# A change to a kernel

A Trainium2 kernel in raw Bass. Each change is traced through the code before it is run; then its result is given, and at the end why.

## The inputs

From the reference program:

~~~python
kernel_name = 'mk_seq_preln_d1_jaxref_r8_aaf74a'
_drawn_inputs = setup_inputs
def setup_inputs(seed: int=0):
    np.random.seed(seed)
    _w = jnp.asarray
    def _L0_attn_setup():
        import jax, jax.numpy as jnp
        import numpy as np
        import math
        N_HEADS, D_HEAD, D_MODEL = (16, 64, 128)
        B, S = (4, 256)
        NEG_MASK = -100000.0
        key = jax.random.key(seed)
        ks = jax.random.split(key, 9)
        bound = math.sqrt(6.0 / (D_MODEL + D_HEAD))
        def w(k):
            return jax.random.uniform(k, (N_HEADS, D_MODEL, D_HEAD), jnp.float32, -bound, bound)
        return {'x': jax.random.normal(ks[0], (B, S, D_MODEL), jnp.float32), 'Q_w': w(ks[1]), 'Q_b': jnp.zeros((N_HEADS, D_HEAD), jnp.float32), 'K_w': w(ks[2]), 'K_b': jnp.zeros((N_HEADS, D_HEAD), jnp.float32), 'V_w': w(ks[3]), 'V_b': jnp.zeros((N_HEADS, D_HEAD), jnp.float32), 'O_w': jax.random.uniform(ks[4], (N_HEADS, D_HEAD, D_MODEL), jnp.float32, -bound, bound), 'O_b': jnp.zeros((D_MODEL,), jnp.float32)}
    _L0_attn_in = _L0_attn_setup()
    def _L0_ffn_setup():
        import jax, jax.numpy as jnp
        import numpy as np
        E = 8
        H = 128
        D = 128
        TOP_K = 2
        key = jax.random.key(seed)
        k0, k1, k2, k3 = jax.random.split(key, 4)
        x = jax.random.normal(k0, (1, 256, H), dtype=jnp.float32)
        router_w = jax.random.normal(k1, (E, H), dtype=jnp.float32) * (1.0 / np.sqrt(H))
        up_proj = jax.random.normal(k2, (E, H, 2 * D), dtype=jnp.float32) * (1.0 / np.sqrt(H))
        down_proj = jax.random.normal(k3, (E, D, H), dtype=jnp.float32) * (1.0 / np.sqrt(D))
        return {'x': x, 'router_w': router_w, 'up_proj': up_proj, 'down_proj': down_proj}
    _L0_ffn_in = _L0_ffn_setup()
    _d = {'L0_attn_x': _L0_attn_in['x'], 'L0_attn_Q_w': _L0_attn_in['Q_w'], 'L0_attn_Q_b': _L0_attn_in['Q_b'], 'L0_attn_K_w': _L0_attn_in['K_w'], 'L0_attn_K_b': _L0_attn_in['K_b'], 'L0_attn_V_w': _L0_attn_in['V_w'], 'L0_attn_V_b': _L0_attn_in['V_b'], 'L0_attn_O_w': _L0_attn_in['O_w'], 'L0_attn_O_b': _L0_attn_in['O_b'], 'L0_ffn_router_w': _L0_ffn_in['router_w'], 'L0_ffn_up_proj': _L0_ffn_in['up_proj'], 'L0_ffn_down_proj': _L0_ffn_in['down_proj']}
    _x0 = _d['L0_attn_x']
    _d['L0_attn_x'] = jax.random.normal(jax.random.fold_in(jax.random.key(seed), 1), (4, 512, 128), dtype=_x0.dtype)
    del _x0
    return _d
def setup_inputs(seed=0):
    import zlib
    import numpy as np
    out = dict(_drawn_inputs(seed))
    spreads = {'L0_attn_Q_b': (0.0, 0.1),
     'L0_attn_K_b': (0.0, 0.1),
     'L0_attn_V_b': (0.0, 0.1),
     'L0_attn_O_b': (0.0, 0.1)}
    factors = {}
    for name, (base, spread) in spreads.items():
        noise = np.random.default_rng([zlib.crc32(name.encode()), seed]).standard_normal(out[name].shape)
        drawn = base * np.exp(spread * noise) if base else spread * noise
        out[name] = jnp.asarray(drawn.astype(out[name].dtype))
    for name, factor in factors.items():
        out[name] = (out[name] * factor).astype(out[name].dtype)
    return out
~~~

## The kernel

This version passes the check below. Parts that the changes do not touch are left out, as marked.

~~~python
from contextlib import ExitStack
import concourse.bass as bass
from concourse import mybir
F32 = mybir.dt.float32
F16 = mybir.dt.float16
BF16 = mybir.dt.bfloat16
ALU = mybir.AluOpType
ACT = mybir.ActivationFunctionType
AX_X = mybir.AxisListType.X
P = 128
WS = 16.0
EPS = 1e-5
NEG = -1e30
def build(nc, x, Q_w, Q_b, K_w, K_b, V_w, V_b, O_w, O_b, router_w, up_proj, down_proj, out):
    B, S, D = x.shape
    H, _, DH = Q_w.shape
    E, _, D2 = up_proj.shape
    assert D == P and 2 * DH == P and S == 4 * P and D2 == 2 * P and B == 4
    QT = S // P
    TILES = B * QT
    PAIRS = H // 2
    STEPS = PAIRS * B
    SC = WS * WS * DH ** 0.5
    VW = DH + 1
    VAL, MAX, ROW, EXP, ATT, STORE = 2, 2, 3, 4, 5, 6
    x_t = x.rearrange("b (t p) d -> p (b t) d", p=P)
    out_t = out.rearrange("b (t p) d -> p (b t) d", p=P)
    with ExitStack() as ctx:
        def sem(name):
            return ctx.enter_context(nc.semaphore(name))
        ARENA = 53000
        arena = ctx.enter_context(nc.sbuf_tensor("arena", [P, ARENA], F32))
        at = [0]
# ... lines 34 to 38 left out
        def f32(a, *shape):
            n = 1
            for k in shape:
                n *= k
            v = arena[:, a:a + n]
            return v if len(shape) == 1 else v.rearrange(*names(shape), **sizes(shape))
# ... lines 45 to 55 left out
        identf = f32(cut(P), P)
        mask = f16(cut(S // 2), S, dt=BF16)
        cols = f32(cut(32), 4, PAIRS)
        routh = f16(cut(E // 2), E)
        routl = f16(cut(E // 2), E)
        stats = f32(cut(TILES * 6), TILES, 6)
        mv = f32(cut(TILES * 2), TILES, 2)
        rstd = f32(cut(TILES), TILES)
        xTh = f16(cut(TILES * P // 2), TILES * P)
        xTl = f16(cut(TILES * P // 2), TILES * P)
        wqh, wql, wkh, wkl, wvh, wvl = (f16(cut(H * DH // 2), PAIRS, P) for _ in range(6))
# ... lines 67 to 70 left out
        ATh = f16(at_at, PAIRS, B, S)
        ATl = f16(at_at + PAIRS * TILES * P // 2, PAIRS, B, S)
        stack_at = cut(4 * 2 * 4 * S // 2)
        KLO, KHI, QHL, QSH = range(4)
        stack = f16(stack_at, 4, 4, 2, S)
        src_at = cut(2 * 4 * S // 2)
# ... lines 77 to 87 left out
        bias = f32(cut(4), 3)
        An = f32(cut(S), QT, P)
        xraw = f32(at_at, TILES, P)
        wraw = [f32(at_at + TILES * P + i * H * DH, PAIRS, P) for i in range(3)]
        xn = f32(at_at + TILES * P + 3 * H * DH, TILES, P)
        small = f32(at_at + 2 * TILES * P + 3 * H * DH, P)
        raw2 = f32(later_at, 4 * 1024)
        oraw = raw2[:, 0:PAIRS * P]
        upraw = raw2[:, 1024:1024 + E * D2]
        dnraw = raw2[:, 3072:3072 + E * P]
        w2_at = later_at + 4096
# ... lines 99 to 109 stand in the diff
        hl = f16(ph_at + 4 * S // 2, 4, S)
# ... lines 111 to 117 stand in the diff
        st_b = bank[2:4]
        sn_b = bank[4:6]
        o_b = bank[6:8]
        x_in = [sem(f"x_in{b}") for b in range(B)]
        w_in = [sem(f"w_in{i}") for i in range(3)]
        small_in = sem("small_in")
        ident_done, const_done = sem("ident_done"), sem("const_done")
        stat_done, ln_done = sem("stat_done"), sem("ln_done")
        sd_done, rs_done = sem("sd_done"), sem("rs_done")
        xt_mm, xh_done, xl_done = sem("xt_mm"), sem("xh_done"), sem("xl_done")
        cols_mm, cols_done = sem("cols_mm"), sem("cols_done")
        wh_done, wl_done = sem("wh_done"), sem("wl_done")
# ... lines 130 to 132 left out
        dup_done = [sem("dup_done0"), sem("dup_done1")]
        shift_in = [sem("shift_in0"), sem("shift_in1")]
        sn_mm, max_done, mt_mm, mrow_done = sem("sn_mm"), sem("max_done"), sem("mt_mm"), sem("mrow_done")
        st_mm, exp_done, tri_done = sem("st_mm"), sem("exp_done"), sem("tri_done")
        pha_done, phd_done, pl_done = sem("pha_done"), sem("phd_done"), sem("pl_done")
        av_mm, rec_done, norm_done = sem("av_mm"), sem("rec_done"), sem("norm_done")
        at_mm, ath_done, atl_done = sem("at_mm"), sem("ath_done"), sem("atl_done")
# ... lines 140 to 145 stand in the diff
        rout_mm, chain, gexp_in, gexp_done, gate_done = (
            sem("rout_mm"), sem("chain"), sem("gexp_in"), sem("gexp_done"), sem("gate_done"))
        up_mm, sil_done, h_done, hh_done, hl_done = (
            sem("up_mm"), sem("sil_done"), sem("h_done"), sem("hh_done"), sem("hl_done"))
        dn_mm, acc_done, out_done = sem("dn_mm"), sem("acc_done"), sem("out_done")
# ... lines 151 to 156 left out
        def wait(eng, s, value):
            if not isinstance(value, int) or value > 0:
                eng.wait_ge(s, value)
        def live(n):
            k, c = n
            return not isinstance(k, int) or 0 <= B * k + c < STEPS
        def minus(n, d):
            return (n[0], n[1] - d)
        def where(n):
            k, c = n
            return k + c // B, c % B
        def pipeline(eng, step, between=None):
            for c in range(STORE):
                if between:
                    between(c)
                step((0, c))
            with eng.Fori(1, PAIRS - 1) as k:
# ... lines 174 to 182 stand in the diff
                    step((e, c))
            for c in range(lag):
                step((E, c))
# ... lines 186 to 188 left out
        PH_ACT = [0, 1, 2, 4]
        def ph_wait(eng, n, u):
            if u in PH_ACT:
                eng.wait_ge(pha_done, count(n, len(PH_ACT), PH_ACT.index(u) + 1))
            else:
                rest = [w for w in range(5) if w not in PH_ACT]
# ... lines 195 to 203 left out
        def _(sp):
            def load_x(b):
                sp.dma_start(xraw[:, QT * b:QT * b + QT, :], x_t[:, QT * b:QT * b + QT, :]).then_inc(x_in[b], 16)
            def load_w(i):
                sp.dma_start(wraw[i].rearrange("p a (h d) -> p (a h) d", h=2),
# ... lines 209 to 220 stand in the diff
            def step(s):
                m = minus(s, ROW)
                if live(m):
                    sp.wait_ge(mrow_done, count(m, 1, 1))
                    sp.dma_start(stack[DH:DH + 1, m[1] % 4, QSH, :, :].rearrange("p h (t q) -> p (h t) q", t=QT),
                                 mrow[0:8, m[1] % 2, :]).then_inc(shift_in[m[1] % 2], 16)
                if live(s):
                    r, p = s[1] % 4, s[1] % 2
                    if isinstance(s[0], int):
                        sp.wait_ge(lo_done, count(s, 2, 2))
                    wait(sp, st_mm, count(s, 5, -15))
                    for h in range(2):
                        own = slice(DH * h, DH * h + DH)
# ... lines 234 to 248 stand in the diff
            sp.wait_ge(out_done, 16 * B)
        @block.gpsimd
        def _(pool):
# ... lines 252 to 254 left out
            g.memset(identf, 0.0).then_inc(ident_done, 1)
# ... lines 256 to 266 left out
            for kind in (KLO, QSH):
                g.memset(arena[DH:P, stack_at:stack_at + 8 * 2 * S].rearrange("p (r k n) -> p r k n", r=4, k=4)[:, :, kind, :],
                         0.0).then_inc(ident_done, 1)
            pool.wait_ge(ident_done, 8)
            for h in range(2):
                g.memset(stack[DH:DH + 1, :, KLO, h, :], SC).then_inc(ident_done, 1)
# ... lines 273 to 278 stand in the diff
                    pool.wait_ge(exp_done, count(m, 5, w + 1))
                if live(n):
                    if u == 0:
                        wait(pool, av_mm, count(n, 2, -2))
                    ph_wait(pool, n, u)
                    g.tensor_tensor(Pl[:, n[1] % 2, u, :], P32[:, (5 * n[1] + u) % 4, :], Ph[:, n[1] % 2, u, :],
                                    ALU.subtract).then_inc(pl_done, 1)
                if live(m):
# ... lines 287 to 293 left out
                    g.affine_select(out=v, in_=v, compare_op=ALU.is_ge, fill=0.0, base=0, pattern=pattern,
                                    channel_multiplier=-1).then_inc(tri_done, 1)
            def step(s):
                m, n = minus(s, EXP), minus(s, EXP + 1)
                low_then_tri((n, 3), (m, 0))
                low_then_tri((n, 4), (m, 1))
# ... lines 300 to 308 stand in the diff
                    wait(pool, dn_mm, count(n, 1, -3))
                    g.tensor_tensor(hl[:, n[1] % 4, :], h32[:, n[1] % 2, :], hh[:, n[1] % 4, :],
                                    ALU.subtract).then_inc(hl_done, 1)
            for c in range(B):
                moe((0, c))
            with pool.Fori(1, E) as e:
                for c in range(B):
                    moe((e, c))
        @block.scalar
        def _(act):
            a = nc.scalar
# ... lines 320 to 353 stand in the diff
                wait(act, pl_done, count(m, 5, u - 3))
                a.activation(P32[:, idx % 4, :], st_b[idx % 2][:, :], ACT.Exp, scale=1.0 / SC).then_inc(exp_done, 1)
            def high(m, u):
                idx = 5 * m[1] + u
                if u == PH_ACT[0]:
                    wait(act, av_mm, count(m, 2, -2))
                act.wait_ge(tri_done, count(m, 5, u + 1))
                a.activation(Ph[:, m[1] % 2, u, :], P32[:, idx % 4, :], ACT.Identity).then_inc(pha_done, 1)
            def step(s):
# ... lines 363 to 393 left out
                if live(t):
                    a.activation(ATh[:, k, b, :], proj_b[1][:, :], ACT.Identity,
                                 bias=bias[:, 2:3]).then_inc(ath_done, 1)
# ... lines 397 to 401 left out
            def halves_high(s, i):
                r = s[1] % 2
                if s[1] % B == 0 and i == 0:
                    act.wait_ge(qkbias_done, where(s)[0] + 1)
                act.wait_ge(proj_mm, count(s, 2, i + 1))
                if i == 0:
                    wait(act, dup_done[r], halfcount(s, 96, 0))
                a.activation(halves[:, r, (2, 1)[i], :], proj_b[i][:, :], ACT.Identity,
# ... lines 410 to 425 stand in the diff
                a.activation(sil[:, n[1] % 2, :], bank[n[1] % 2][:, :], ACT.Silu, scale=1.0 / WS).then_inc(sil_done, 1)
            def hhigh(n):
                act.wait_ge(h_done, count(n, 1, 1))
                wait(act, dn_mm, count(n, 1, -3))
                a.activation(hh[:, n[1] % 4, :], h32[:, n[1] % 2, :], ACT.Identity).then_inc(hh_done, 1)
            def moe(n):
                if live(n):
                    silu(n)
# ... lines 434 to 440 stand in the diff
            links = [0]
            def link(ins):
# ... lines 443 to 492 stand in the diff
                    wait(dve, mt_mm, count(m, 1, -1))
                dve.wait_ge(sn_mm, count(m, 5, g + 1))
                idx = 5 * m[1] + g
                wait(dve, max_done, count(m, 8, ([0] + SN_CUM)[g]))
                v.memset(dummy[:, 3:4], 0.0)
                for h, i, first in SN[g]:
# ... lines 499 to 507 left out
            def halves_low(s, i):
                hi, lo = ((2, 3), (1, 0))[i]
# ... lines 510 to 515 left out
            def step(s):
# ... lines 517 to 561 left out
                if live(t):
                    dve.wait_ge(ath_done, count(t, 1, 1))
                    v.scalar_tensor_tensor(ATl[:, k0(t), t[1] % B, :], proj_b[1][:, :], bias[:, 2:3],
                                           ATh[:, k0(t), t[1] % B, :], ALU.add, ALU.subtract).then_inc(atl_done, 1)
                if live(w):
                    maxima(w, 4)
            def k0(n):
# ... lines 569 to 630 stand in the diff
                    wait(dve, hl_done, count(n, 1, -1))
                    dve.wait_ge(sil_done, count(n, 1, 1))
                    v.tensor_tensor(h32[:, n[1] % 2, :], bank[2 + n[1] % 2][:, :], sil[:, n[1] % 2, :],
                                    ALU.mult).then_inc(h_done, 1)
                m = minus(n, 2)
                if live(m):
                    e, b = where(m)
                    dve.wait_ge(dn_mm, count(m, 1, 1))
# ... lines 639 to 648 stand in the diff
                pe.matmul(dst, ah, bh, start=first, stop=False)
                pe.matmul(dst, ah, bl, start=False, stop=False)
                return pe.matmul(dst, al, bh, start=False, stop=last)
            def x_transposed(b):
                pe.wait_ge(ln_done, QT * (b + 1))
                for t in range(QT):
                    mm = pe.transpose(bank[XT_BANK[b]][:, P * t:P * t + P], xn[:, QT * b + t, :], identf)
                mm.then_inc(xt_mm, 1)
            pe.wait_ge(ident_done, 3)
# ... lines 658 to 669 stand in the diff
                    wait(pe, vl_done, count(s, 1, -VAL))
                else:
                    wait(pe, atl_done, count(s, 1, -STORE))
                if i == 0:
                    wait(pe, lo_done, count(s, 2, -1))
                else:
                    wait(pe, lo_done, count(s, 2, 0))
                if isinstance(s[0], int) and s[0] == 0:
                    pe.wait_ge(xl_done, b + 1)
                    pe.wait_ge(wl_done, i + 1)
                rows = slice(S * b, S * b + S)
                wh, wl = ((wqh, wql), (wkh, wkl))[i]
                three(proj_b[i][:, :], wh[:, k, :], wl[:, k, :], xTh[:, rows], xTl[:, rows]).then_inc(proj_mm, 1)
            def values(v):
                k, b = where(v)
                s = (v[0], v[1] + VAL)
# ... lines 686 to 692 stand in the diff
                mm.then_inc(v_mm, 1)
            def scores_t(m, u):
# ... lines 695 to 697 left out
                wait(pe, exp_done, count(m, 5, u - 1))
                for h, j, first in ST[u]:
                    keys, rows = slice(P * j, P * j + P), slice(P * j, S)
                    dst = st_b[idx % 2][:, first:first + S - P * j]
                    st = stack[:, r, :, h]
                    pe.matmul(dst, st[:, KHI, keys], st[:, QHL, rows], start=True, stop=False)
                    mm = pe.matmul(dst, st[:, KLO, keys], st[:, QSH, rows], start=False, stop=True)
                mm.then_inc(st_mm, 1)
            def scores_n(m, g):
                idx, r = 5 * m[1] + g, m[1] % 4
                if g == 0:
                    pe.wait_ge(dup_done[m[1] % 2], halfcount(m, 96, 96))
                if g == 1:
                    wait(pe, mrow_done, count(m, 1, 0))
                wait(pe, max_done, count(m, 8, ([-2, 0] + SN_CUM)[g]))
                for h, i, first in SN[g]:
                    st = stack[:, r, :, h]
                    mm = pe.matmul(sn_b[idx % 2][:, first:first + P * (i + 1)], st[:, QHL, P * i:P * i + P],
                                   st[:, KHI, 0:P * (i + 1)], start=True, stop=True)
                mm.then_inc(sn_mm, 1)
            def attend(m, h):
# ... lines 719 to 721 left out
                for i in range(QT):
                    dst = o_b[h][:, VW * i:VW * i + VW]
                    for j in range(i + 1):
                        vh, vl = Vh[:, m[1] % 4, j, h, :], Vl[:, m[1] % 4, j, h, :]
                        ph, pl = p_block(Ph, m, h, j, i), p_block(Pl, m, h, j, i)
                        pe.matmul(dst, ph, vh, start=(j == 0), stop=False)
                        pe.matmul(dst[:, 0:DH], ph, vl, start=False, stop=False)
                        mm = pe.matmul(dst, pl, vh, start=False, stop=(j == i))
# ... lines 730 to 742 stand in the diff
                    scores_n(w, 1)
                if live(s):
# ... lines 745 to 750 stand in the diff
                    scores_n(w, 2)
                if live(m):
                    scores_t(m, 2)
                if live(t):
                    pe.wait_ge(norm_done, count(t, 2, 2))
                    wait(pe, lo_done, count(s, 2, 2) if live(s) else 2 * STEPS)
                    wait(pe, atl_done, count(t, 1, 0))
# ... lines 758 to 763 stand in the diff
                    scores_t(m, 3)
                if live(a):
                    attend(a, 0)
                if live(w):
# ... lines 768 to 803 stand in the diff
                    three(bank[2 * i + n[1] % 2][:, :], uph[:, e, cs], upl[:, e, cs],
                          xTh[:, rows], xTl[:, rows]).then_inc(up_mm, 1)
            def down(m):
                e, b = where(m)
                pe.wait_ge(hl_done, count(m, 1, 1))
# ... lines 809 to 815 stand in the diff
                if live(n):
                    up(n)
                m = minus(n, 2)
# ... lines 819 to 826 stand in the diff
def kernel(**inputs):
    import numpy as _np
# ... lines 829 to 844 left out
~~~

## The check

Each version is built for the chip and then run in the instruction-level simulator with its race detector on. The run must end, and the outputs must be finite and agree with the reference within bounds. A version can fail by a data race, a semaphore race, a deadlock, NaN or inf, wrong values, a read of memory that it has not written, or a refusal by the build. The simulator fills memory that was never written with NaN and refuses most reads of bytes that still belong to an earlier tile.

## Change 1, to the kernel above

~~~diff
--- before.py
+++ after.py
@@ -99,11 +99,10 @@
         oh, ol = (f16(w2_at + i * 512, PAIRS, P) for i in range(2))
         uph, upl = (f16(w2_at + 1024 + i * 1024, E, D2) for i in range(2))
         dnh, dnl = (f16(w2_at + 3072 + i * 512, E, P) for i in range(2))
-        x1 = f32(stack_at + 4096 + P, TILES, P)
+        x1 = f32(stack_at + 2048 + P, TILES, P)
         xn2 = f32(src_at, TILES, P)
         xres = f32(stack_at, TILES, P)
         obb = f32(stack_at + 2048, P)
-        xob = f32(stack_at + 2048 + P, TILES, P)
         sil = f32(p32_at, 2, S)
         h32 = f32(p32_at + 2 * S, 2, S)
         hh = f16(ph_at, 4, S)
@@ -111,7 +110,9 @@
         gl_at = ph_at + 4 * S
         G = [f32(gl_at + i * TILES * E, TILES, E) for i in range(8)]
         g1 = [f32(gl_at + 8 * TILES * E + i * TILES, TILES) for i in range(4)]
-        assert gl_at + 8 * TILES * E + 4 * TILES < at[0] and stack_at + 3 * TILES * P + P <= src_at
+        assert gl_at + 8 * TILES * E + 4 * TILES < at[0] and stack_at + 2 * TILES * P + P <= src_at
+        OUT_BANK = [0, 4, 0, 4]
+        X2_BANK = [2, 3, 6, 7]
         XT_BANK = [6, 7, 2, 3]
         bank = [ctx.enter_context(nc.psum_tensor(f"bank{i}", [P, 512], F32)) for i in range(8)]
         proj_b = bank[0:2]
@@ -140,6 +141,7 @@
         x2_in, w2_in = sem("x2_in"), [sem(f"w2_in{i}") for i in range(3)]
         w2h_done, w2l_done = sem("w2h_done"), sem("w2l_done")
         xob_done = sem("xob_done")
+        wvs_done, wvl_done = sem("wvs_done"), sem("wvl_done")
         o_mm, x1_done = sem("o_mm"), sem("x1_done")
         stat2_done, sd2_done, rs2_done, ln2_done = sem("stat2_done"), sem("sd2_done"), sem("rs2_done"), sem("ln2_done")
         x2t_mm, x2h_done, x2l_done = sem("x2t_mm"), sem("x2h_done"), sem("x2l_done")
@@ -174,9 +176,13 @@
                 for c in range(STORE - B, STORE):
                     step((k, c))
             for c in range(STORE - B, STORE + B):
+                if between:
+                    between(B * (PAIRS - 1) + c)
                 step((PAIRS - 1, c))
-        def pipeline_moe(eng, step, lag):
+        def pipeline_moe(eng, step, lag, between=None):
             for c in range(B):
+                if between:
+                    between(c)
                 step((0, c))
             with eng.Fori(1, E) as e:
                 for c in range(B):
@@ -209,12 +215,12 @@
                              (Q_w, K_w, V_w)[i].rearrange("h m d -> m h d")).then_inc(w_in[i], 16)
             load_x(0)
             load_w(0)
+            load_w(1)
+            load_x(1)
             sp.dma_start(small[0:8, :], Q_b.rearrange("(a h) d -> a (h d)", h=2)).then_inc(small_in, 16)
             sp.dma_start(small[8:16, :], K_b.rearrange("(a h) d -> a (h d)", h=2)).then_inc(small_in, 16)
             sp.dma_start(small[16:24, :], V_b.rearrange("(a h) d -> a (h d)", h=2)).then_inc(small_in, 16)
             sp.dma_start(small[24:32, :], router_w).then_inc(small_in, 16)
-            load_x(1)
-            load_w(1)
             load_x(2)
             load_x(3)
             load_w(2)
@@ -234,15 +240,25 @@
                         sp.dma_start(stack[0:DH, r, 0:3, h, :], halves[own, p, 0:3, :]).then_inc(dup_done[p], 16)
                         sp.dma_start(stack[0:DH, r, QSH, h, :], halves[own, p, 2, :]).then_inc(dup_done[p], 16)
                         sp.dma_start(stack[DH:P, r, 1:3, h, :], halves[own, p, 1:4:2, :]).then_inc(dup_done[p], 16)
+            def prepare(c):
+                if c == 2:
+                    sp.dma_start(oraw.rearrange("p (a m) -> p a m", a=PAIRS),
+                                 O_w.rearrange("(a h) d m -> (h d) a m", h=2)).then_inc(w2_in[0], 16)
+                if c in (4, 5):
+                    half = slice(E // 2 * (c - 4), E // 2 * (c - 3))
+                    sp.dma_start(upraw.rearrange("p (e n) -> p e n", e=E)[:, half, :],
+                                 up_proj[half].rearrange("e h n -> h e n")).then_inc(w2_in[1], 16)
+                if c == STEPS:
+                    sp.dma_start(dnraw.rearrange("p (e n) -> p e n", e=E),
+                                 down_proj.rearrange("e h n -> h e n")).then_inc(w2_in[2], 16)
+                if c == STEPS + 1:
+                    sp.wait_ge(st_mm, 5 * (STEPS - 3))
+                    sp.dma_start(xres[:, :, :], x_t).then_inc(x2_in, 16)
+                if c == STEPS + 2:
+                    sp.wait_ge(st_mm, 5 * (STEPS - 2))
+                    sp.dma_start(obb[:, :], O_b.rearrange("(a m) -> a m", a=1).broadcast_to([P, D])).then_inc(x2_in, 16)
             sp.wait_ge(const_done, 1)
-            pipeline(sp, step)
-            sp.wait_ge(av_mm, 2 * STEPS)
-            sp.dma_start(oraw.rearrange("p (a m) -> p a m", a=PAIRS),
-                         O_w.rearrange("(a h) d m -> (h d) a m", h=2)).then_inc(w2_in[0], 16)
-            sp.dma_start(xres[:, :, :], x_t).then_inc(x2_in, 16)
-            sp.dma_start(obb[:, :], O_b.rearrange("(a m) -> a m", a=1).broadcast_to([P, D])).then_inc(x2_in, 16)
-            sp.dma_start(upraw.rearrange("p (e n) -> p e n", e=E), up_proj.rearrange("e h n -> h e n")).then_inc(w2_in[1], 16)
-            sp.dma_start(dnraw.rearrange("p (e n) -> p e n", e=E), down_proj.rearrange("e h n -> h e n")).then_inc(w2_in[2], 16)
+            pipeline(sp, step, prepare)
             for b in range(B):
                 sp.wait_ge(acc_done, 4 * B * (E - 1) + 4 * (b + 1))
                 sp.dma_start(out_t[:, QT * b:QT * b + QT, :], x1[:, QT * b:QT * b + QT, :]).then_inc(out_done, 16)
@@ -273,6 +289,10 @@
             pool.wait_ge(ident_done, 10)
             g.memset(dummy[:, 1:2], 0.0).then_inc(const_done, 1)
             pool.wait_ge(const_done, 1)
+            pool.wait_ge(wvs_done, 1)
+            pool.wait_ge(wh_done, 3)
+            g.tensor_tensor(wvl.rearrange("p a n -> p (a n)"), wraw[2].rearrange("p a n -> p (a n)"),
+                            wvh.rearrange("p a n -> p (a n)"), ALU.subtract).then_inc(wvl_done, 1)
             def low_then_tri(lo, mask_of):
                 (n, u), (m, w) = lo, mask_of
                 if live(m):
@@ -300,9 +320,6 @@
                 for u in range(3):
                     low_then_tri((m, u), (m, u + 2))
             pipeline(pool, step)
-            pool.wait_ge(x2_in, 32)
-            for t in range(TILES):
-                g.tensor_tensor(xob[:, t, :], xres[:, t, :], obb[:, :], ALU.add).then_inc(xob_done, 1)
             def moe(n):
                 if live(n):
                     pool.wait_ge(hh_done, count(n, 1, 1))
@@ -320,34 +337,59 @@
             act.wait_ge(ident_done, 1)
             a.activation(dummy[:, 0:1], dummy[:, 0:1], ACT.Sqrt).then_inc(cols_done, 1)
             def weights_high(i):
+                src = wraw[i].rearrange("p a n -> p (a n)")
                 act.wait_ge(w_in[i], 16)
-                a.activation((wqh, wkh, wvh)[i].rearrange("p a n -> p (a n)"), wraw[i].rearrange("p a n -> p (a n)"),
+                a.activation((wqh, wkh, wvh)[i].rearrange("p a n -> p (a n)"), src,
                              ACT.Identity, scale=WS).then_inc(wh_done, 1)
-            def root(b):
-                act.wait_ge(stat_done, 9 * (b + 1))
-                a.activation(rstd[:, QT * b:QT * b + QT], rstd[:, QT * b:QT * b + QT], ACT.Sqrt).then_inc(sd_done, 1)
+                if i == 2:
+                    a.activation(src, src, ACT.Identity, scale=WS).then_inc(wvs_done, 1)
+            def normalise(b, src, dst, ready, done):
+                act.wait_ge(ready, 2 * (b + 1))
+                for t in range(QT * b, QT * b + QT):
+                    a.activation(dst[:, t, :], src[:, t, :], ACT.Identity, bias=mv[:, t, 0:1],
+                                 scale=rstd[:, t:t + 1]).then_inc(done, 1)
+            def root(b, ready, done):
+                act.wait_ge(ready, 9 * (b + 1))
+                a.activation(rstd[:, QT * b:QT * b + QT], rstd[:, QT * b:QT * b + QT], ACT.Sqrt).then_inc(done, 1)
             def x_high(b):
                 act.wait_ge(xt_mm, b + 1)
                 a.activation(xTh[:, S * b:S * b + S], bank[XT_BANK[b]][:, :], ACT.Identity).then_inc(xh_done, 1)
-            root(0)
+            root(0, stat_done, sd_done)
+            normalise(0, xraw, xn, rs_done, ln_done)
             weights_high(0)
             x_high(0)
             act.wait_ge(cols_mm, 1)
             a.activation(cols.rearrange("p a n -> p (a n)"), bank[4][:, 0:32], ACT.Identity, scale=WS).then_inc(cols_done, 1)
             act.wait_ge(cols_done, 2)
             a.activation(routh, cols[:, 3, :], ACT.Identity).then_inc(cols_done, 1)
-            root(1)
-            x_high(1)
             weights_high(1)
+            root(1, stat_done, sd_done)
+            normalise(1, xraw, xn, rs_done, ln_done)
             def prepare(c):
                 if c == 1:
-                    root(2)
+                    x_high(1)
                     weights_high(2)
+                    root(2, stat_done, sd_done)
+                    normalise(2, xraw, xn, rs_done, ln_done)
                 if c == 2:
                     x_high(2)
-                    root(3)
+                    root(3, stat_done, sd_done)
+                    normalise(3, xraw, xn, rs_done, ln_done)
                 if c == 3:
                     x_high(3)
+                if c == 5:
+                    later_high(0)
+                if c == STEPS + 2:
+                    later_high(1)
+                if c == STEPS + 3:
+                    later_high(2)
+                if c == STEPS + 5:
+                    root(0, stat2_done, sd2_done)
+                    normalise(0, x1, xn2, rs2_done, ln2_done)
+            def later_high(i):
+                raw, dst = ((oraw, oh), (upraw, uph), (dnraw, dnh))[i]
+                act.wait_ge(w2_in[i], (16, 32, 16)[i])
+                a.activation(dst.rearrange("p a n -> p (a n)"), raw, ACT.Identity, scale=WS).then_inc(w2h_done, 1)
             def expo(m, u):
                 idx = 5 * m[1] + u
                 act.wait_ge(st_mm, count(m, 5, u + 1))
@@ -410,16 +452,24 @@
                              bias=bias[:, i:i + 1]).then_inc(hi_done, 1)
             act.wait_ge(const_done, 1)
             pipeline(act, step, prepare)
-            for i, (raw, dst) in enumerate(((oraw, oh), (upraw, uph), (dnraw, dnh))):
-                act.wait_ge(w2_in[i], 16)
-                a.activation(dst.rearrange("p a n -> p (a n)"), raw, ACT.Identity, scale=WS).then_inc(w2h_done, 1)
-            for b in range(B):
-                act.wait_ge(stat2_done, 9 * (b + 1))
-                a.activation(rstd[:, QT * b:QT * b + QT], rstd[:, QT * b:QT * b + QT], ACT.Sqrt).then_inc(sd2_done, 1)
+            def x2_high(b):
                 act.wait_ge(x2t_mm, b + 1)
-                a.activation(xTh[:, S * b:S * b + S], bank[2 + b % 2][:, :], ACT.Identity).then_inc(x2h_done, 1)
-            act.wait_ge(gexp_in, 1)
-            a.activation(G[2], G[1], ACT.Exp).then_inc(gexp_done, 1)
+                a.activation(xTh[:, S * b:S * b + S], bank[X2_BANK[b]][:, :], ACT.Identity).then_inc(x2h_done, 1)
+            def gate_exp(i):
+                tiles = slice(TILES // 2 * i, TILES // 2 * i + TILES // 2)
+                act.wait_ge(gexp_in, i + 1)
+                a.activation(G[2][:, tiles, :], G[1][:, tiles, :], ACT.Exp, scale=1.0 / WS).then_inc(gexp_done, 1)
+            x2_high(0)
+            for b in range(1, B):
+                root(b, stat2_done, sd2_done)
+                normalise(b, x1, xn2, rs2_done, ln2_done)
+                if b < B - 1:
+                    x2_high(b)
+            gate_exp(0)
+            def prepare2(c):
+                if c == 2:
+                    x2_high(B - 1)
+                    gate_exp(1)
             def silu(n):
                 act.wait_ge(up_mm, count(n, 2, 1))
                 wait(act, h_done, count(n, 1, -1))
@@ -434,7 +484,7 @@
                 m = minus(n, 1)
                 if live(m):
                     hhigh(m)
-            pipeline_moe(act, moe, 1)
+            pipeline_moe(act, moe, 1, prepare2)
         @block.vector
         def _(dve):
             v = nc.vector
@@ -443,50 +493,76 @@
                 links[0] += 1
                 ins.then_inc(chain, 1)
                 dve.wait_ge(chain, links[0])
-            def layernorm_stats(b, src, done):
+            def statistics(b, src, done):
                 for t in range(QT * b, QT * b + QT):
                     v.bn_stats(stats[:, t, :], src[:, t, :]).then_inc(done, 1)
+                dve.wait_ge(done, 9 * b + QT)
+                for t in range(QT * b, QT * b + QT):
+                    v.bn_aggr(mv[:, t, :], stats[:, t, :]).then_inc(done, 1)
+                dve.wait_ge(done, 9 * b + 2 * QT)
+                v.tensor_scalar(rstd[:, QT * b:QT * b + QT], mv[:, QT * b:QT * b + QT, 1], EPS, None,
+                                ALU.add).then_inc(done, 1)
+            def inverse(b, root_done, done):
+                tiles = slice(QT * b, QT * b + QT)
+                dve.wait_ge(root_done, b + 1)
+                v.reciprocal(rstd[:, tiles], rstd[:, tiles]).then_inc(done, 1)
+                dve.wait_ge(done, 2 * b + 1)
+                v.scalar_tensor_tensor(mv[:, tiles, 0], mv[:, tiles, 0], -1.0, rstd[:, tiles],
+                                       ALU.mult, ALU.mult).then_inc(done, 1)
             def layernorm(b):
-                tiles = slice(QT * b, QT * b + QT)
                 dve.wait_ge(x_in[b], 16)
-                layernorm_stats(b, xraw, stat_done)
-                dve.wait_ge(stat_done, 9 * b + QT)
-                for t in range(QT * b, QT * b + QT):
-                    v.bn_aggr(mv[:, t, :], stats[:, t, :]).then_inc(stat_done, 1)
-                dve.wait_ge(stat_done, 9 * b + 2 * QT)
-                v.tensor_scalar(rstd[:, tiles], mv[:, tiles, 1], EPS, None, ALU.add).then_inc(stat_done, 1)
-                dve.wait_ge(sd_done, b + 1)
-                v.reciprocal(rstd[:, tiles], rstd[:, tiles]).then_inc(rs_done, 1)
-                dve.wait_ge(rs_done, b + 1)
-                for t in range(QT * b, QT * b + QT):
-                    v.tensor_scalar(xn[:, t, :], xraw[:, t, :], mv[:, t, 0:1], rstd[:, t:t + 1],
-                                    ALU.subtract, ALU.mult).then_inc(ln_done, 1)
+                statistics(b, xraw, stat_done)
+                inverse(b, sd_done, rs_done)
             def x_low(b):
                 dve.wait_ge(xh_done, b + 1)
                 v.tensor_tensor(xTl[:, S * b:S * b + S], bank[XT_BANK[b]][:, :], xTh[:, S * b:S * b + S],
                                 ALU.subtract).then_inc(xl_done, 1)
             def weights_low(i):
-                hi, lo = ((wqh, wql), (wkh, wkl), (wvh, wvl))[i]
+                hi, lo = ((wqh, wql), (wkh, wkl))[i]
                 dve.wait_ge(wh_done, 1 + i)
                 v.scalar_tensor_tensor(lo.rearrange("p a n -> p (a n)"), wraw[i].rearrange("p a n -> p (a n)"), WS,
                                        hi.rearrange("p a n -> p (a n)"), ALU.mult, ALU.subtract).then_inc(wl_done, 1)
             layernorm(0)
             x_low(0)
             weights_low(0)
+            weights_low(1)
             layernorm(1)
-            x_low(1)
-            weights_low(1)
             dve.wait_ge(cols_done, 3)
             v.tensor_tensor(routl, cols[:, 3, :], routh, ALU.subtract).then_inc(cols_done, 1)
             def prepare(c):
                 if c == 1:
+                    x_low(1)
                     layernorm(2)
-                    weights_low(2)
                 if c == 2:
                     x_low(2)
                     layernorm(3)
                 if c == 3:
                     x_low(3)
+                if c == 5:
+                    later_low(0)
+                if c == STEPS + 2:
+                    later_low(1)
+                if c == STEPS + 3:
+                    later_low(2)
+                    dve.wait_ge(x2_in, 32)
+                    v.tensor_tensor(xres, xres, obb.unsqueeze(1).broadcast_to([P, TILES, P]), ALU.add).then_inc(xob_done, 1)
+                if c == STEPS + 5:
+                    residual(0)
+                    inverse(0, sd2_done, rs2_done)
+            def later_low(i):
+                raw, hi, lo = ((oraw, oh, ol), (upraw, uph, upl), (dnraw, dnh, dnl))[i]
+                dve.wait_ge(w2h_done, i + 1)
+                v.scalar_tensor_tensor(lo.rearrange("p a n -> p (a n)"), raw, WS, hi.rearrange("p a n -> p (a n)"),
+                                       ALU.mult, ALU.subtract).then_inc(w2l_done, 1)
+            def residual(b):
+                tiles = slice(QT * b, QT * b + QT)
+                dve.wait_ge(o_mm, QT * (b + 1))
+                if b == 0:
+                    dve.wait_ge(xob_done, 1)
+                v.scalar_tensor_tensor(x1[:, tiles, :], bank[OUT_BANK[b]][:, :].rearrange("p (t d) -> p t d", t=QT),
+                                       1.0 / (WS * WS), xres[:, tiles, :], ALU.mult, ALU.add).then_inc(x1_done, 1)
+                dve.wait_ge(x1_done, b + 1)
+                statistics(b, x1, stat2_done)
             def maxima(m, g):
                 r = m[1] % 2
                 if g == 0:
@@ -569,62 +645,54 @@
                 return where(n)[0]
             dve.wait_ge(const_done, 1)
             pipeline(dve, step, prepare)
-            for i, (raw, hi, lo) in enumerate(((oraw, oh, ol), (upraw, uph, upl), (dnraw, dnh, dnl))):
-                dve.wait_ge(w2h_done, i + 1)
-                v.scalar_tensor_tensor(lo.rearrange("p a n -> p (a n)"), raw, WS, hi.rearrange("p a n -> p (a n)"),
-                                       ALU.mult, ALU.subtract).then_inc(w2l_done, 1)
-            dve.wait_ge(xob_done, TILES)
-            for b in range(B):
-                tiles = slice(QT * b, QT * b + QT)
-                dve.wait_ge(o_mm, QT * (b + 1))
-                v.scalar_tensor_tensor(x1[:, tiles, :], bank[b % 2][:, :].rearrange("p (t d) -> p t d", t=QT),
-                                       1.0 / (WS * WS), xob[:, tiles, :], ALU.mult, ALU.add).then_inc(x1_done, 1)
-                dve.wait_ge(x1_done, b + 1)
-                layernorm_stats(b, x1, stat2_done)
-                dve.wait_ge(stat2_done, 9 * b + QT)
-                for t in range(QT * b, QT * b + QT):
-                    v.bn_aggr(mv[:, t, :], stats[:, t, :]).then_inc(stat2_done, 1)
-                dve.wait_ge(stat2_done, 9 * b + 2 * QT)
-                v.tensor_scalar(rstd[:, tiles], mv[:, tiles, 1], EPS, None, ALU.add).then_inc(stat2_done, 1)
-                dve.wait_ge(sd2_done, b + 1)
-                v.reciprocal(rstd[:, tiles], rstd[:, tiles]).then_inc(rs2_done, 1)
-                dve.wait_ge(rs2_done, b + 1)
-                for t in range(QT * b, QT * b + QT):
-                    v.tensor_scalar(xn2[:, t, :], x1[:, t, :], mv[:, t, 0:1], rstd[:, t:t + 1],
-                                    ALU.subtract, ALU.mult).then_inc(ln2_done, 1)
+            def x2_low(b):
                 dve.wait_ge(x2h_done, b + 1)
-                v.tensor_tensor(xTl[:, S * b:S * b + S], bank[2 + b % 2][:, :], xTh[:, S * b:S * b + S],
+                v.tensor_tensor(xTl[:, S * b:S * b + S], bank[X2_BANK[b]][:, :], xTh[:, S * b:S * b + S],
                                 ALU.subtract).then_inc(x2l_done, 1)
-            def over_e(t):
-                return t.unsqueeze(2).broadcast_to([P, TILES, E])
-            dve.wait_ge(rout_mm, TILES)
-            link(v.tensor_scalar(G[0], bank[7][:, 0:TILES * E].rearrange("p (t e) -> p t e", e=E),
-                                 1.0 / WS, None, ALU.mult))
+            def gates(i):
+                n = TILES // 2
+                tiles = slice(n * i, n * i + n)
+                logit, shifted, ex, first, cand, second, rest, order = (t[:, tiles, :] for t in G)
+                top, top2, best, total = (t[:, tiles] for t in g1)
+                logit = bank[5][:, E * n * i:E * n * i + E * n].rearrange("p (t e) -> p t e", e=E)
+                def over_e(t):
+                    return t.unsqueeze(2).broadcast_to([P, n, E])
+                dve.wait_ge(rout_mm, n * (i + 1))
+                link(v.tensor_reduce(top, logit, AX_X, ALU.max))
+                v.tensor_tensor(shifted, logit, over_e(top), ALU.subtract).then_inc(gexp_in, 1)
+                dve.wait_ge(gexp_in, i + 1)
+                link(v.scalar_tensor_tensor(cand, shifted, 0.0, order, ALU.is_ge, ALU.mult))
+                link(v.tensor_reduce(best, cand, AX_X, ALU.max))
+                link(v.tensor_tensor(first, cand, over_e(best), ALU.is_ge))
+                link(v.scalar_tensor_tensor(rest, first, NEG, shifted, ALU.mult, ALU.add))
+                link(v.tensor_reduce(top2, rest, AX_X, ALU.max))
+                link(v.tensor_tensor(cand, rest, over_e(top2), ALU.is_ge))
+                link(v.tensor_tensor(cand, cand, order, ALU.mult))
+                link(v.tensor_reduce(best, cand, AX_X, ALU.max))
+                link(v.tensor_tensor(second, cand, over_e(best), ALU.is_ge))
+                link(v.tensor_tensor(first, first, second, ALU.add))
+                dve.wait_ge(gexp_done, i + 1)
+                link(v.tensor_tensor(ex, ex, first, ALU.mult))
+                link(v.tensor_reduce(total, ex, AX_X, ALU.add))
+                link(v.reciprocal(total, total))
+                v.scalar_tensor_tensor(G[0][:, tiles, :], ex, 1.0 / (WS * WS), over_e(total),
+                                       ALU.mult, ALU.mult).then_inc(gate_done, 1)
             for e in range(E):
                 v.memset(G[7][:, :, e], float(E - e)).then_inc(chain, 1)
             links[0] += E
-            link(v.tensor_reduce(g1[0], G[0], AX_X, ALU.max))
-            link(v.tensor_tensor(G[1], G[0], over_e(g1[0]), ALU.subtract))
-            v.tensor_copy(G[6], G[1]).then_inc(gexp_in, 1)
-            dve.wait_ge(gexp_in, 1)
-            def pick(values, onehot):
-                link(v.tensor_reduce(g1[1], values, AX_X, ALU.max))
-                link(v.tensor_tensor(G[4], values, over_e(g1[1]), ALU.is_ge))
-                link(v.tensor_tensor(G[4], G[4], G[7], ALU.mult))
-                link(v.tensor_reduce(g1[2], G[4], AX_X, ALU.max))
-                link(v.tensor_tensor(onehot, G[4], over_e(g1[2]), ALU.is_ge))
-            pick(G[6], G[3])
-            link(v.tensor_scalar(G[5], G[3], NEG, None, ALU.mult))
-            link(v.tensor_tensor(G[6], G[6], G[5], ALU.add))
-            pick(G[6], G[5])
-            link(v.tensor_tensor(G[3], G[3], G[5], ALU.add))
-            dve.wait_ge(gexp_done, 1)
-            link(v.tensor_tensor(G[4], G[2], G[3], ALU.mult))
-            link(v.tensor_reduce(g1[1], G[4], AX_X, ALU.add))
-            link(v.tensor_scalar(g1[2], g1[1], WS * WS, None, ALU.mult))
-            link(v.reciprocal(g1[3], g1[2]))
-            v.tensor_tensor(G[0], G[4], over_e(g1[3]), ALU.mult).then_inc(gate_done, 1)
-            dve.wait_ge(gate_done, 1)
+            x2_low(0)
+            for b in range(1, B):
+                residual(b)
+                inverse(b, sd2_done, rs2_done)
+                if b < B - 1:
+                    x2_low(b)
+            dve.wait_ge(chain, links[0])
+            gates(0)
+            def prepare2(c):
+                if c == 2:
+                    x2_low(B - 1)
+                    gates(1)
+                    dve.wait_ge(gate_done, 2)
             def moe(n):
                 if live(n):
                     dve.wait_ge(up_mm, count(n, 2, 2))
@@ -639,10 +707,10 @@
                     wait(dve, acc_done, count(m, 4, -8))
                     for t in range(QT):
                         tile = QT * b + t
-                        v.scalar_tensor_tensor(x1[:, tile, :], bank[4 + m[1] % 2][:, P * t:P * t + P],
+                        v.scalar_tensor_tensor(x1[:, tile, :], bank[6 + m[1] % 2][:, P * t:P * t + P],
                                                G[0][:, tile, bass.ds(e, 1)], x1[:, tile, :],
                                                ALU.mult, ALU.add).then_inc(acc_done, 1)
-            pipeline_moe(dve, moe, 2)
+            pipeline_moe(dve, moe, 2, prepare2)
         @block.tensor
         def _(pe):
             def three(dst, ah, al, bh, bl, first=True, last=True):
@@ -658,12 +726,24 @@
             x_transposed(0)
             pe.wait_ge(small_in, 64)
             pe.transpose(bank[4][:, 0:32], small[0:32, :], identf[0:32, 0:32]).then_inc(cols_mm, 1)
-            x_transposed(1)
             def prepare(c):
                 if c == 2:
                     pe.wait_ge(cols_done, 2)
-                if c in (2, 3):
+                if c in (1, 2, 3):
                     x_transposed(c)
+            def project_out(s, t):
+                if not isinstance(s[0], int) or B * s[0] + s[1] < STEPS + STORE - B + 1:
+                    return
+                b = B * s[0] + s[1] - (STEPS + STORE - B + 1)
+                if t == 0:
+                    pe.wait_ge(w2l_done, 1)
+                    pe.wait_ge(atl_done, STEPS - B + b + 1)
+                    wait(pe, x1_done, b - 1)
+                for c in range(PAIRS):
+                    tok = slice(P * t, P * t + P)
+                    mm = three(bank[OUT_BANK[b]][:, P * t:P * t + P], ATh[:, c, b, tok], ATl[:, c, b, tok],
+                               oh[:, c, :], ol[:, c, :], first=(c == 0), last=(c == PAIRS - 1))
+                mm.then_inc(o_mm, 1)
             def project(s, i):
                 k, b = where(s)
                 if i == 0:
@@ -686,7 +766,7 @@
                 pe.wait_ge(lo_done, count(s, 2, 1) if live(s) else 2 * STEPS)
                 wait(pe, vl_done, count(v, 1, 0))
                 if isinstance(v[0], int) and v[0] == 0:
-                    pe.wait_ge(wl_done, 3)
+                    pe.wait_ge(wvl_done, 1)
                 for t in range(QT):
                     tok = slice(S * b + P * t, S * b + P * t + P)
                     mm = three(proj_b[0][:, P * t:P * t + P], xTh[:, tok], xTl[:, tok], wvh[:, k, :], wvl[:, k, :])
@@ -730,13 +810,13 @@
                 mm.then_inc(av_mm, 1)
             def step(s):
                 v, w, x, m, a, t = (minus(s, d) for d in (VAL, MAX, ROW, EXP, ATT, STORE))
+                if live(w):
+                    scores_n(w, 0)
+                if live(s):
+                    project(s, 0)
                 if live(x):
                     pe.wait_ge(max_done, count(x, 8, 8))
                     pe.transpose(sn_b[(5 * x[1] + 4) % 2][0:8, 0:P], mneg[:, x[1] % 2, :], identf).then_inc(mt_mm, 1)
-                if live(w):
-                    scores_n(w, 0)
-                if live(s):
-                    project(s, 0)
                 if live(m):
                     scores_t(m, 0)
                 if live(w):
@@ -745,6 +825,7 @@
                     project(s, 1)
                 if live(m):
                     scores_t(m, 1)
+                project_out(s, 0)
                 if live(v):
                     values(v)
                 if live(w):
@@ -758,6 +839,7 @@
                     for q in range(QT):
                         mm = pe.transpose(proj_b[1][:, P * q:P * q + P], An[:, q, :], identf)
                     mm.then_inc(at_mm, 1)
+                project_out(s, 1)
                 if live(w):
                     scores_n(w, 3)
                 if live(m):
@@ -768,36 +850,45 @@
                     scores_n(w, 4)
                 if live(a):
                     attend(a, 1)
+                project_out(s, 2)
                 if live(m):
                     scores_t(m, 4)
+                project_out(s, 3)
             pipeline(pe, step, prepare)
-            pe.wait_ge(w2l_done, 1)
-            pe.wait_ge(atl_done, STEPS)
-            pe.wait_ge(mrow_done, STEPS)
+            def x2_transposed(b):
+                pe.wait_ge(ln2_done, QT * (b + 1))
+                for t in range(QT):
+                    mm = pe.transpose(bank[X2_BANK[b]][:, P * t:P * t + P], xn2[:, QT * b + t, :], identf)
+                mm.then_inc(x2t_mm, 1)
             def router(b):
-                pe.wait_ge(ln2_done, QT * (b + 1))
-                wait(pe, x2l_done, b - 1)
-                for t in range(QT):
-                    mm = pe.transpose(bank[2 + b % 2][:, P * t:P * t + P], xn2[:, QT * b + t, :], identf)
-                mm.then_inc(x2t_mm, 1)
                 pe.wait_ge(x2l_done, b + 1)
                 for t in range(QT * b, QT * b + QT):
                     tok = slice(P * t, P * t + P)
-                    three(bank[7][:, E * t:E * t + E], xTh[:, tok], xTl[:, tok], routh, routl).then_inc(rout_mm, 1)
-            for b in range(B):
-                wait(pe, x1_done, b - 1)
-                for t in range(QT):
-                    for c in range(PAIRS):
-                        tok = slice(P * t, P * t + P)
-                        mm = three(bank[b % 2][:, P * t:P * t + P], ATh[:, c, b, tok], ATl[:, c, b, tok],
-                                   oh[:, c, :], ol[:, c, :], first=(c == 0), last=(c == PAIRS - 1))
-                    mm.then_inc(o_mm, 1)
-                if b:
-                    router(b - 1)
-            router(B - 1)
+                    three(bank[5][:, E * t:E * t + E], xTh[:, tok], xTl[:, tok], routh, routl).then_inc(rout_mm, 1)
+            pe.wait_ge(mrow_done, STEPS)
+            pe.wait_ge(exp_done, 5 * STEPS)
+            x2_transposed(0)
+            last = (PAIRS - 1, STORE + B)
+            project_out(last, 0)
+            project_out(last, 1)
+            x2_transposed(1)
+            router(0)
+            project_out(last, 2)
+            project_out(last, 3)
+            x2_transposed(2)
+            router(1)
+            def prepare2(c):
+                if c == 1:
+                    router(2)
+                if c == 2:
+                    x2_transposed(B - 1)
+                if c == 3:
+                    router(B - 1)
             def up(n):
                 e, b = where(n)
                 rows = slice(S * b, S * b + S)
+                if isinstance(e, int) and e == 0:
+                    pe.wait_ge(x2l_done, b + 1)
                 wait(pe, h_done, count(n, 1, -1))
                 for i in range(2):
                     cs = slice(P * i, P * i + P)
@@ -809,7 +900,7 @@
                 wait(pe, acc_done, count(m, 4, -4))
                 for t in range(QT):
                     tok = slice(P * t, P * t + P)
-                    mm = three(bank[4 + m[1] % 2][:, tok], hh[:, m[1] % 4, tok], hl[:, m[1] % 4, tok],
+                    mm = three(bank[6 + m[1] % 2][:, tok], hh[:, m[1] % 4, tok], hl[:, m[1] % 4, tok],
                                dnh[:, e, :], dnl[:, e, :])
                 mm.then_inc(dn_mm, 1)
             def moe(n):
@@ -819,8 +910,7 @@
                 if live(m):
                     down(m)
             pe.wait_ge(w2l_done, 3)
-            pe.wait_ge(x1_done, B)
-            pipeline_moe(pe, moe, 2)
+            pipeline_moe(pe, moe, 2, prepare2)
 _INS = ['L0_attn_x', 'L0_attn_Q_w', 'L0_attn_Q_b', 'L0_attn_K_w', 'L0_attn_K_b', 'L0_attn_V_w', 'L0_attn_V_b',
         'L0_attn_O_w', 'L0_attn_O_b', 'L0_ffn_router_w', 'L0_ffn_up_proj', 'L0_ffn_down_proj']
 _OUTS = [((4, 512, 128), 'float32')]
~~~

### Trace

1. Hunks in order.
 - `x1` moves to `stack_at + 2048 + P`; `xob` goes; `OUT_BANK = [0, 4, 0, 4]` and `X2_BANK = [2, 3, 6, 7]` appear.
 - `wvs_done` and `wvl_done` are added.
 - `pipeline` calls `between` in its tail; `pipeline_moe` gains `between`.
 - SP: load order; `prepare` issues `oraw`, `upraw`, `dnraw`, `xres`, `obb` inside the pipeline.
 - Pool: computes `wvl`, drops `xob`.
 - ACT: applies both normalisations, scales `wraw[2]` in place, takes `later_high`, `gate_exp`, `prepare2`.
 - DVE: `statistics`, `inverse`, `later_low`, `residual`, and `gates` in two halves from bank 5.
 - PE: `project_out` inside the tail, transpose of `mneg` after `project(s, 0)`, routers split, `down` on banks 6 and 7.

2. Trip numbers. PAIRS = 8, STEPS = 32. The pipeline runs steps 0 to 5, then 6 to 29 in the loop, then `c` 2 to 9 with k = 7, that is 30 to 37. `between` gets 0 to 5 and 30 to 37, so `c == STEPS + 5` (37) is reached. `project_out` starts at 35: b = 0, 1, 2 at steps 35, 36, 37, and `last = (7, 10)` gives 38, b = 3.

3. Are the early loads put over live `stack` bytes? One `r` is 4·2·512/2 = 2048 words. `xres` covers r = 0, last used by m = 28; `sp.wait_ge(st_mm, 5 * (STEPS - 3))` is 145 = 5·29. `obb` is in r = 1, last used by m = 29; the wait is 150 = 5·30. `x1` is words 2176 to 4224, in r = 1 and the start of r = 2 (m = 30). DVE writes it after `o_mm` 4, which PE reaches after `scores_t(31, 4)`. MATMULs complete in program order, by the Trainium skill's tensor engine page, so those bytes are free.
 `raw2` sits at `later_at`, whose cut is left out; no overlap can be shown from the printed lines.

4. First layernorm. `statistics` gives 4 + 4 + 1 = 9 increments, matching `9 * (b + 1)` in `root`. `inverse` gives two, matching `2 * (b + 1)`, with `dve.wait_ge(done, 2 * b + 1)` between its dependent instructions. The activation computes x·rstd − mean·rstd, as before.
 Order: DVE `layernorm(1)` follows `weights_low(1)`, needing `wh_done` 2, which ACT raises before `root(1)`. At c = 1, ACT `x_high(1)` needs `xt_mm` 2, which PE raises in its own `prepare(1)` from `ln_done` 8, normalised before the pipeline. No cycle is formed.

5. `wvl`. ACT writes `wvh`, then scales `wraw[2]` onto itself; Pool waits `wvs_done` 1 and `wh_done` 3 before subtracting. `values` waits `wvl_done` 1, and `wl_done` now reaches 2, which is all `project` asks. Operands are in SBUF. `wraw[2]` lies under `ATh` pair 4, written many steps later through PE. Ordered.

6. Reordered transpose. `scores_n(w, 0)` uses the bank of 5w, and the `mneg` transpose of x = w − 1 that of 5w − 1, the other one. The earlier transpose of w − 2 shares the bank of 5w, but `pe.wait_ge`-style `wait(pe, mrow_done, count(m, 1, 0))` at the previous step's g = 1 already covered w − 2.

7. `project_out` banks. Bank 0 at step 35: `values(31)` ran at step 33, and `atl_done` 29 follows on DVE; the Vl lines are left out, so that link is inferred only. Bank 4 at step 36: `max_done` 256 was awaited at the step 34 transpose and `mrow_done` 31 at `scores_n(31, 1)`. Reuse of bank 0 for b = 2 waits `x1_done` 1, and of bank 4 for b = 3 waits 2. DVE's `residual(0)` in `prepare(37)` needs `o_mm` 4 from step 35 and `xob_done` 1 from `prepare(35)`, so PE's step 37 wait is met.

8. Later weights and residual. `w2_in[1]` takes two DMAs and is awaited at 32, the full total; `x2_in` likewise at 32. `w2h_done` counts 1, 2, 3 in call order on ACT. `xob_done` 1 guards the in-place sum.

9. X2 banks. Banks 2 and 3 follow `exp_done` 160; bank 6 follows `norm_done` 64, awaited at step 37. `down(0)` on bank 6 comes after `router(2)` has waited `x2l_done` 3; `down(1)` on bank 7 comes after `router(3)` waited 4. `up(n)` for e = 0 waits `x2l_done` n + 1, so banks 2 and 3 are read out first.

10. Bank 5, the logits. Bank 5 is `sn_b[1]`; `mrow_done` 32 frees it. Does every router write stay apart from every DVE read of it?
 `gates(0)` waits `rout_mm` 8, satisfied by `router(0)` and `router(1)`, then reads bank 5 columns 0 to 63 in `tensor_reduce(top, logit, ...)` and `tensor_tensor(shifted, logit, ...)`.
 PE leaves `router(1)`, runs `up(0)`, and in `prepare2(1)` runs `router(2)`, writing bank 5 columns 64 to 95. Its one wait is `pe.wait_ge(x2l_done, b + 1)`, value 3.
 DVE order is `x2_low(2)` (raising `x2l_done` to 3), `residual(3)`, `inverse(3)`, `gates(0)`. So the wait is met before `gates(0)` begins. `up(0)` waits only `x2l_done` 1. No wait on `gexp_in` exists on PE.
 In the other direction, `gates(0)` asks for 8, not 12, so it does not wait for `router(2)` either.

11. Is a disjoint-column access excused? The two are on all 128 partitions of one bank. The Trainium skill's PSUM page says a PE write with a VectorE read on one bank and quadrant collides even at disjoint columns, and that the guard must be by bank × quadrant. Timing may separate them, since DVE first does `residual(3)` and waits for ACT, but no semaphore does. The old code waited `rout_mm` TILES, after which nothing wrote the bank; that full wait was removed.

12. `router(3)` waits `x2l_done` 4, raised by `x2_low(3)` after `gates(0)` on DVE, and `gates(1)` waits 16. That pair is ordered; only `router(2)` against `gates(0)` is open.

13. Gate arithmetic. Logits stay scaled by WS; `scale=1.0 / WS` in the exp restores it, and comparisons are unaffected. `G[7]` is filled and awaited through `chain`. `G[0]` is complete by `gate_done` 2 before the first accumulation at n = 2.

14. Weighing: layout, counts and values close, and no deadlock appears. The remaining fault is the unordered access to bank 5 by PE `router(2)` and DVE `gates(0)`. The race detector is expected to report it as a bank conflict; the doubt is whether it judges disjoint columns or actual overlap in time.

Verdict before the run: it fails with a data race (chance of passing: 36 in 100).

### Result

The version failed with a data race.

~~~text
PsumBankConflict: PSUM bank conflict (core 0): DVE READ(bank5) and the earlier PE WRITE(bank5) both use PSUM bank 5, partitions 0-31, and nothing orders them: the earlier instruction is PE instruction #3879 and engine DVE is only synchronized with PE instructions through #3861.
Prior Instruction I-4914 :  PE Matmult out=[dt.float32@bank5_set+88:[[512, 128], [1, 8]]] in=[dt.float16@arena_set+832:[[106000, 128], [1, 8]], dt.float16@arena_set+4592:[[106000, 128], [1, 128]]] start_tensor_calc=False stop_tensor_calc=True tile_size=(128, 128) tile_position=(0, 0)  update:S[rout_mm]++1
Current Instruction I-2308 : DVE TensorReduce wait:S[rout_mm]>=8 out=[dt.float32@arena_set+47688:[[53000, 128], [1, 8]]] in=[dt.float32@bank5_set:[[512, 128], [8, 8], [1, 8]]] op=AluOpType.max axis=AxisListType.X  update:S[chain]++1
~~~

## Trying a fix

Step 10 found this fault: PE #3879 is the last matmul of `router(2)` (`bank5` offset 88, tile 11); DVE's I-2308 is `gates(0)`'s first reduce, whose `rout_mm` 8 synchronizes only through #3861. `router(2)` must wait until `gates(0)` finishes its bank reads: `gexp_in` 1.

~~~diff
--- before.py
+++ after.py
@@ -880,4 +880,5 @@
             def prepare2(c):
                 if c == 1:
+                    pe.wait_ge(gexp_in, 1)
                     router(2)
                 if c == 2:
~~~

`gexp_in` 1 comes from the second and last bank 5 read of `gates(0)`, which waits for the first through `chain`. That half needs only `router(1)`, so no cycle forms; its second increment follows `x2_transposed(3)`, after the new wait. `router(3)` is already held by `x2l_done` 4. The `up` and `down` banks recount as ordered. The remaining risk is a later fault in the expert loop that the stop hid. Chance of passing: 85 in 100.

The patched version passed the check.

The run confirms that `pe.wait_ge(gexp_in, 1)` cures the fault in the simulator; the patched version was not run on a chip. It gives up the possible overlap of `router(2)`, and of the PE work queued behind it, with the DVE work up to the second bank read of `gates(0)`, which includes `residual(3)` and `inverse(3)`, since DVE runs them first. The half split and the later part of `gates(0)` stay as the change meant them. No printed line shows another place to mend.

## Why change 1 failed

The Trainium skill's PSUM page gives the rule: PE and DVE accesses to one bank and quadrant must be ordered, even at disjoint columns. Before the change, DVE waited `rout_mm` for all `TILES`, so the logits were read once, after the last router write.

A run on a chip could be harmed: the page gives a collision error and wrong reads when the accesses coincide. Whether they coincide there is not run; `residual(3)` may separate them.

The trace in hindsight. Step 10 decided it, step 11 named the deciding rule, and step 12 correctly kept `router(3)` and `gates(1)` out.

The doubt in step 14, whether disjoint columns count, is settled for the checker: they do.

Step 3 left the `raw2` placement open and step 7 inferred the `values(31)` link, both over left-out lines. The patched version keeps those lines and passes the simulator, which settles nothing about a chip.

To carry over. When a change splits one full wait on a shared PSUM bank into partial waits, check whether the producer may already be writing the next part of that bank while the consumer reads the first; disjoint columns in the same quadrant do not excuse it.
